# A change to a kernel

A Trainium2 kernel in Tile for eight cores. Each change is traced through the code before it is run; then its result is given, and at the end why.

## The inputs

From the reference program:

~~~python
kernel_name = 'mk_prb_d1_jaxref_r8_989fe9'
_drawn_inputs = setup_float32
def setup_float32(seed: int=0):
    np.random.seed(seed)
    _w = jnp.asarray
    def _L0_attn_setup():
        import jax, jax.numpy as jnp
        import numpy as np
        H = 16
        TOPK_RATIO = 0.05
        LN_EPS = 1e-05
        def _layernorm(t, gamma, beta):
            mu = t.mean(-1, keepdims=True)
            var = t.var(-1, keepdims=True)
            return (t - mu) * jax.lax.rsqrt(var + LN_EPS) * gamma + beta
        key = jax.random.key(0)
        ks = jax.random.split(key, 4)
        B, N, C = (2, 256, 128)
        x = jax.random.normal(ks[0], (B, N, C), dtype=jnp.float32)
        Wqkv = jax.random.normal(ks[1], (3 * C, C), dtype=jnp.float32) * (1.0 / np.sqrt(C))
        Wproj = jax.random.normal(ks[2], (C, C), dtype=jnp.float32) * (1.0 / np.sqrt(C))
        return {'x': x, 'Wqkv': Wqkv, 'bqkv': jnp.zeros((3 * C,), jnp.float32), 'q_gamma': jnp.ones((C // H,), jnp.float32), 'q_beta': jnp.zeros((C // H,), jnp.float32), 'k_gamma': jnp.ones((C // H,), jnp.float32), 'k_beta': jnp.zeros((C // H,), jnp.float32), 'alpha': jnp.full((H,), 0.5, jnp.float32), 'Wproj': Wproj, 'bproj': jnp.zeros((C,), jnp.float32)}
    _L0_attn_in = _L0_attn_setup()
    def _L0_ffn_setup():
        import jax, jax.numpy as jnp
        import numpy as np
        NUM_OPS, B, T, D = (8, 8, 64, 128)
        key = jax.random.key(0)
        k1, k2, k3, k4 = jax.random.split(key, 4)
        x = jax.random.normal(k1, (B, T, D), dtype=jnp.float32)
        W = jax.random.normal(k2, (NUM_OPS, D, D), dtype=jnp.float32) * 0.02
        b = jnp.zeros((NUM_OPS, D), dtype=jnp.float32)
        logits = 0.001 * jax.random.normal(k3, (NUM_OPS,), dtype=jnp.float32)
        u = jax.random.uniform(k4, (NUM_OPS,), dtype=jnp.float32, minval=1e-06, maxval=1.0 - 1e-06)
        return {'x': x, 'W': W, 'b': b, 'logits': logits, 'u': u}
    _L0_ffn_in = _L0_ffn_setup()
    _d = {'L0_attn_x': _L0_attn_in['x'], 'L0_attn_Wqkv': _L0_attn_in['Wqkv'], 'L0_attn_bqkv': _L0_attn_in['bqkv'], 'L0_attn_q_gamma': _L0_attn_in['q_gamma'], 'L0_attn_q_beta': _L0_attn_in['q_beta'], 'L0_attn_k_gamma': _L0_attn_in['k_gamma'], 'L0_attn_k_beta': _L0_attn_in['k_beta'], 'L0_attn_alpha': _L0_attn_in['alpha'], 'L0_attn_Wproj': _L0_attn_in['Wproj'], 'L0_attn_bproj': _L0_attn_in['bproj'], 'L0_ffn_W': _L0_ffn_in['W'], 'L0_ffn_b': _L0_ffn_in['b'], 'L0_ffn_logits': _L0_ffn_in['logits'], 'L0_ffn_u': _L0_ffn_in['u']}
    _x0 = _d['L0_attn_x']
    _d['L0_attn_x'] = jax.random.normal(jax.random.fold_in(jax.random.key(0), 1), (32, 256, 128), dtype=_x0.dtype)
    del _x0
    return _d
def setup_float32(seed=0):
    import zlib
    import numpy as np
    out = dict(_drawn_inputs(seed))
    spreads = {'L0_attn_bqkv': (0.0, 0.1),
     'L0_attn_q_gamma': (1.0, 0.2),
     'L0_attn_q_beta': (0.0, 0.1),
     'L0_attn_k_gamma': (1.0, 0.2),
     'L0_attn_k_beta': (0.0, 0.8),
     'L0_attn_alpha': (0.5, 0.6),
     'L0_attn_bproj': (0.0, 0.1),
     'L0_ffn_b': (0.0, 0.1)}
    factors = {}
    for name, (base, spread) in spreads.items():
        noise = np.random.default_rng([zlib.crc32(name.encode()), seed]).standard_normal(out[name].shape)
        drawn = base * np.exp(spread * noise) if base else spread * noise
        out[name] = jnp.asarray(drawn.astype(out[name].dtype))
    for name, factor in factors.items():
        out[name] = (out[name] * factor).astype(out[name].dtype)
    return out
def setup_inputs():
    return {k: jnp.asarray(v).astype(jnp.bfloat16) for k, v in setup_float32(0).items()}
~~~

## The kernel

This version passes the check below.

~~~python
import numpy as np
import ml_dtypes
import concourse.bass as bass
from concourse import mybir
F32, F16, BF16 = mybir.dt.float32, mybir.dt.float16, mybir.dt.bfloat16
ALU = mybir.AluOpType
AF = mybir.ActivationFunctionType
AX = mybir.AxisListType
NB = 4
SCALE = 1.0 / float(np.sqrt(8.0))
EPS = 1e-5
def input_shard_spec():
    return {"L0_attn_x": (("core_a", "core_b", "hbm"), None, None)}
def kernel(tc, ins, outs):
    nc = tc.nc
    V, A, G, T, S = nc.vector, nc.scalar, nc.gpsimd, nc.tensor, nc.sync
    x, out = ins["L0_attn_x"], outs[0]
    blk = (np.arange(128)[:, None] // 8 == np.arange(128)[None, :] // 8).astype(np.float32)
    eye = np.eye(128, dtype=np.float32)
    c16 = nc.inline_tensor(np.concatenate([eye, eye - blk / 8, blk], 1).astype(np.float16), name="c16")
    c32 = nc.inline_tensor((blk / 8).astype(np.float32), name="c32")
    pad = np.zeros((128, 2, 4, 32), np.float32)
    for j in range(4):
        pad[:, 0, j, 8 * j:8 * j + 8] = 1.0
        pad[:, 1, j, 8 * j:8 * j + 8] = 2e-8
    cbf = nc.inline_tensor(pad.reshape(128, 256).astype(ml_dtypes.bfloat16), name="cbf")
    io8 = nc.inline_tensor(np.tile(np.arange(8, dtype=np.float32), (128, 1)), name="io8")
    def dram_ap(t, off, ap):
        base = t[tuple(slice(None) for _ in t.shape)]
        return bass.AP(base.tensor, base.offset + off, ap)
    with (
        tc.sbuf_pool(name="const", bufs=1) as cp,
        tc.sbuf_pool(name="batch", bufs=2) as bp,
        tc.sbuf_pool(name="work", bufs=4) as wp,
        tc.psum_pool(name="ps", bufs=1) as pp,
    ):
        A.preload_act_table_set("natural_log_exp_and_others")
        xts = []
        for b in range(NB):
            xt = cp.tile([128, 2, 128], BF16, name=f"xt{b}")
            xts.append(xt)
        S.dma_start(out=xts[0][:], in_=x[0].rearrange("(p t) c -> p t c", t=2))
        k16 = cp.tile([128, 3, 128], F16, name="k16")
        A.dma_start(out=k16[:], in_=c16[:, :].rearrange("p (a b) -> p a b", a=3))
        ident, cmat, bmask = k16[:, 0, :], k16[:, 1, :], k16[:, 2, :]
        wq = cp.tile([128, 3, 128], BF16, name="wq")
        S.dma_start(out=wq[:], in_=ins["L0_attn_Wqkv"].rearrange("(s o) c -> o s c", s=3))
        bavg = cp.tile([128, 128], F32, name="bavg")
        A.dma_start(out=bavg[:], in_=c32[:, :])
        bqk = cp.tile([128, 2], BF16, name="bqk")
        S.dma_start(out=bqk[:], in_=dram_ap(ins["L0_attn_bqkv"], 0, [[1, 128], [128, 2]]))
        gbb = cp.tile([128, 4], BF16, name="gbb")
        for i, nm in enumerate(("L0_attn_q_gamma", "L0_attn_k_gamma", "L0_attn_q_beta", "L0_attn_k_beta")):
            (S if i % 2 else A).dma_start(out=gbb[:, i:i + 1], in_=dram_ap(ins[nm], 0, [[0, 16], [1, 8], [1, 1]]))
        for b in range(1, NB):
            S.dma_start(out=xts[b][:], in_=x[b].rearrange("(p t) c -> p t c", t=2))
        onesp = cp.tile([128, 2, 4, 32], BF16, name="onesp")
        S.dma_start(out=onesp[:], in_=cbf[:, :].rearrange("p (a j c) -> p a j c", a=2, j=4))
        bv = cp.tile([128, 128], BF16, name="bv")
        S.dma_start(out=bv[:], in_=dram_ap(ins["L0_attn_bqkv"], 256, [[0, 128], [1, 128]]))
        wp_ = cp.tile([128, 128], BF16, name="wp_")
        S.dma_start(out=wp_[:], in_=ins["L0_attn_Wproj"][:, :])
        wb = cp.tile([128, 8, 256], BF16, name="wb")
        S.dma_start(out=wb[:, :, 0:128], in_=ins["L0_ffn_W"].rearrange("n d e -> d n e"))
        A.dma_start(out=wb[:, :, 128:256], in_=dram_ap(ins["L0_ffn_b"], 0, [[0, 128], [128, 8], [1, 128]]))
        bpr = cp.tile([128, 128], BF16, name="bpr")
        S.dma_start(out=bpr[:], in_=dram_ap(ins["L0_attn_bproj"], 0, [[0, 128], [1, 128]]))
        alb = cp.tile([128, 1], BF16, name="alb")
        A.dma_start(out=alb[:], in_=dram_ap(ins["L0_attn_alpha"], 0, [[1, 16], [0, 8], [1, 1]]))
        lu = cp.tile([128, 2, 8], BF16, name="lu")
        S.dma_start(out=lu[:, 0, :], in_=dram_ap(ins["L0_ffn_logits"], 0, [[0, 128], [1, 8]]))
        A.dma_start(out=lu[:, 1, :], in_=dram_ap(ins["L0_ffn_u"], 0, [[0, 128], [1, 8]]))
        iota = cp.tile([128, 8], F32, name="iota")
        A.dma_start(out=iota[:], in_=io8[:, :])
        epst = cp.tile([128, 1], F32, name="epst")
        V.memset(epst[:], EPS)
        gb = cp.tile([128, 4], F32, name="gb")
        V.tensor_copy(gb[:], gbb[:])
        KP = [cp.tile([128, 4, 256], F16, name=f"KP{b}") for b in range(NB)]
        QP = [cp.tile([128, 4, 256], F16, name=f"QP{b}") for b in range(NB)]
        for b in range(NB):
            G.memset(KP[b][:], 1.0)
        QTM = [cp.tile([128, 2, 4, 4, 32], F16, name=f"QTM{b}") for b in range(2)]
        VP = [cp.tile([128, 2, 16, 32], BF16, name=f"VP{b}") for b in range(2)]
        VS = [cp.tile([128, 2, 132], BF16, name=f"VS{b}") for b in range(2)]
        for b in range(2):
            G.memset(QTM[b][:], 0.0)
            G.memset(VP[b][:], 0.0)
            G.memset(VS[b][:], 1.0)
        pw = pp.tile([128, 512], F32, name="ms", tag="ms", bufs=2)
        T.matmul(pw[:, 0:128], lhsT=wq[:, 0, :], rhs=cmat, start=True, stop=True)
        T.matmul(pw[:, 128:256], lhsT=wq[:, 1, :], rhs=cmat, start=True, stop=True)
        T.matmul(pw[:, 256:384], lhsT=wq[:, 2, :], rhs=ident, start=True, stop=True)
        T.matmul(pw[:, 384:386], lhsT=cmat, rhs=bqk[:], start=True, stop=True)
        wqk = cp.tile([128, 256], F16, name="wqk")
        A.copy(out=wqk[:], in_=pw[:, 0:256])
        wv = cp.tile([128, 128], BF16, name="wv")
        A.copy(out=wv[:], in_=pw[:, 256:384])
        bqc = cp.tile([128, 2], F32, name="bqc")
        A.copy(out=bqc[:], in_=pw[:, 384:386])
        late = {}
        def late_consts():
            pw2 = pp.tile([128, 512], F32, name="ms", tag="ms", bufs=2)
            T.matmul(pw2[:, 0:128], lhsT=wp_[:], rhs=ident, start=True, stop=True)
            wpt = cp.tile([128, 128], BF16, name="wpt")
            A.copy(out=wpt[:], in_=pw2[:, 0:128])
            al = cp.tile([128, 6], F32, name="al")
            A.activation(al[:, 0:1], alb[:], AF.Abs)
            A.activation(al[:, 1:2], al[:, 0:1], AF.Exp, scale=-1.0)
            A.activation(al[:, 2:3], alb[:], AF.Sign)
            V.tensor_scalar(al[:, 1:2], al[:, 1:2], 1.0, None, op0=ALU.add)
            V.reciprocal(al[:, 3:4], al[:, 1:2])
            V.tensor_scalar(al[:, 3:4], al[:, 3:4], -0.5, None, op0=ALU.add)
            V.tensor_tensor(al[:, 3:4], al[:, 3:4], al[:, 2:3], op=ALU.mult)
            V.tensor_scalar(al[:, 4:5], al[:, 3:4], 0.5, None, op0=ALU.add)
            V.tensor_scalar(al[:, 5:6], al[:, 3:4], -1.0, 0.5, op0=ALU.mult, op1=ALU.add)
            lm = cp.tile([128, 8], F32, name="lm")
            V.max(out=lm[:], in_=lu[:, 0, :])
            el = cp.tile([128, 8], F32, name="el")
            A.activation(el[:], lu[:, 0, :], AF.Exp, bias=lm[:, 0:1], scale=-1.0)
            lnu = cp.tile([128, 8], F32, name="lnu")
            A.activation(lnu[:], lu[:, 1, :], AF.Ln)
            sc = cp.tile([128, 8], F32, name="sc")
            V.tensor_tensor(sc[:], el[:], lnu[:], op=ALU.mult)
            sm = cp.tile([128, 8], F32, name="sm")
            V.max(out=sm[:], in_=sc[:])
            si = cp.tile([128, 8], mybir.dt.uint32, name="si")
            V.max_index(out=si[:], in_max=sm[:], in_values=sc[:])
            sif = cp.tile([128, 1], F32, name="sif")
            V.tensor_copy(sif[:], si[:, 0:1])
            oh = cp.tile([128, 8], F32, name="oh")
            V.tensor_scalar(oh[:], iota[:], sif[:], None, op0=ALU.is_equal)
            wsel = cp.tile([128, 256], F32, name="wsel")
            wtmp = cp.tile([128, 256], F32, name="wtmp")
            G.tensor_scalar(wsel[:], wb[:, 0, :], oh[:, 0:1], 1.0, op0=ALU.mult, op1=ALU.mult)
            for i in range(1, 8):
                G.tensor_scalar(wtmp[:], wb[:, i, :], oh[:, i:i + 1], 1.0, op0=ALU.mult, op1=ALU.mult)
                G.tensor_tensor(wsel[:], wsel[:], wtmp[:], op=ALU.add)
            wf = cp.tile([128, 128], BF16, name="wf")
            G.tensor_copy(wf[:], wsel[:, 0:128])
            bsum = cp.tile([128, 128], F32, name="bsum")
            G.tensor_tensor(bsum[:], wsel[:, 128:256], bpr[:], op=ALU.add)
            late.update(wpt=wpt, wf=wf, bsum=bsum, a=al[:, 4:5], na=al[:, 5:6])
        st = {}
        def prologue(b):
            xt = xts[b]
            bs = bp.tile([128, 2, 6], F32, name="bs")
            mv = bp.tile([128, 2, 2], F32, name="mv")
            for t in range(2):
                V.bn_stats(out=bs[:, t, :], in_=xt[:, t, :])
                V.bn_aggr(out=mv[:, t, :], in_=bs[:, t, :])
            rs = bp.tile([128, 2], F32, name="rs")
            A.activation(rs[:], mv[:, :, 1], AF.Ln, bias=epst[:])
            A.activation(rs[:], rs[:], AF.Exp, scale=-0.5)
            nm = bp.tile([128, 2], F32, name="nm")
            V.scalar_tensor_tensor(nm[:], mv[:, :, 0], -1.0, rs[:], op0=ALU.mult, op1=ALU.mult)
            xn = bp.tile([128, 2, 128], F16, name="xn")
            pt = pp.tile([128, 2, 128], F16, name="pt", tag="ms", bufs=2)
            xnT = bp.tile([128, 256], F16, name="xnT")
            for t in range(2):
                V.tensor_scalar(xn[:, t, :], xt[:, t, :], rs[:, t:t + 1], nm[:, t:t + 1], op0=ALU.mult, op1=ALU.add)
                T.transpose(pt[:, t, :], xn[:, t, :], ident)
            A.copy(out=xnT[:], in_=pt[:])
            pq = pp.tile([128, 2, 256], F32, name="pq", tag="ms", bufs=2)
            for i in range(2):
                T.matmul(pq[:, i, :], lhsT=wqk[:, 128 * i:128 * i + 128], rhs=xnT[:], start=True, stop=True)
            sq = bp.tile([128, 2, 256], F32, name="sq")
            for i in range(2):
                A.activation(sq[:, i, :], pq[:, i, :], AF.Square, bias=bqc[:, i:i + 1])
            pv = pp.tile([128, 2, 256], F32, name="pv", tag="ms", bufs=2)
            T.matmul(pv[:], lhsT=bavg[:], rhs=sq[:], start=True, stop=True)
            rq = bp.tile([128, 2, 256], F32, name="rq")
            A.activation(rq[:], pv[:], AF.Ln, bias=epst[:])
            A.activation(rq[:], rq[:], AF.Exp, scale=-0.5)
            qn = bp.tile([128, 2, 256], F32, name="qn")
            qk = bp.tile([128, 2, 256], F16, name="qk")
            for i in range(2):
                V.scalar_tensor_tensor(qn[:, i, :], pq[:, i, :], bqc[:, i:i + 1], rq[:, i, :], op0=ALU.add, op1=ALU.mult)
                G.tensor_scalar(qk[:, i, :], qn[:, i, :], gb[:, i:i + 1], gb[:, 2 + i:3 + i], op0=ALU.mult, op1=ALU.add)
                dst = (QP if i == 0 else KP)[b]
                for g in range(4):
                    for j in range(4):
                        (S if j % 2 else A).dma_start(out=dst[32 * g:32 * g + 8, j, :], in_=qk[32 * g + 8 * j:32 * g + 8 * j + 8, i, :])
            ptk = pp.tile([128, 2, 2, 128], F16, name="ptk", tag="ms", bufs=2)
            for t in range(2):
                for i in range(2):
                    T.transpose(ptk[:, t, i, :], qk[:, i, 128 * t:128 * t + 128], ident)
            qtm = QTM[b % 2]
            for t in range(2):
                A.copy(out=qtm[:, t, :, :, 0:8].rearrange("p j g d -> p g j d"),
                       in_=ptk[:, t, 0, :].rearrange("p (g j d) -> p g j d", g=4, j=4))
            mx = bp.tile([128, 64], F32, name="mx")
            tk = ptk[:].rearrange("p t i (h d) -> p (t i h) d", d=8)
            V.tensor_reduce(mx[:], tk, axis=AX.X, op=ALU.max)
            ls = bp.tile([128, 64, 8], F16, name="ls")
            V.tensor_tensor(ls[:], tk, mx[:].unsqueeze(2).to_broadcast([128, 64, 8]), op=ALU.subtract)
            ex = bp.tile([128, 2, 2, 128], F16, name="ex")
            A.activation(ex[:], ls[:].rearrange("p (t i h) d -> p t i (h d)", t=2, i=2), AF.Exp)
            sk = bp.tile([128, 2, 16], F32, name="sk")
            V.tensor_reduce(sk[:], ex[:, :, 1, :].rearrange("p t (h d) -> p t h d", d=8), axis=AX.X, op=ALU.add)
            V.reciprocal(sk[:], sk[:])
            kf = bp.tile([128, 2, 16, 8], F16, name="kf")
            for t in range(2):
                G.tensor_tensor(kf[:, t], ex[:, t, 1, :].rearrange("p (h d) -> p h d", d=8),
                                sk[:, t, :].unsqueeze(2).to_broadcast([128, 16, 8]), op=ALU.mult)
            pvv = pp.tile([128, 2, 128], F32, name="pvv", tag="ms", bufs=2)
            for t in range(2):
                T.matmul(pvv[:, t, :], lhsT=xnT[:, 128 * t:128 * t + 128], rhs=wv[:], start=True, stop=True)
            vs, vp = VS[b % 2], VP[b % 2]
            for t in range(2):
                V.tensor_tensor(vs[:, t, 0:128], pvv[:, t, :], bv[:], op=ALU.add)
                a = vp[:, t]
                dst = bass.AP(a.tensor, a.offset, [list(a.ap[0]), [128, 4], [40, 4], [1, 8]])
                G.tensor_copy(dst, vs[:, t, 0:128].rearrange("p (g j d) -> p g j d", g=4, j=4))
            pkv = pp.tile([128, 132], F32, name="pkv", tag="ms", bufs=2)
            for t in range(2):
                T.matmul(pkv[:, 0:129], lhsT=kf[:, t].rearrange("p h d -> p (h d)"), rhs=vs[:, t, 0:129], start=(t == 0), stop=(t == 1))
            kvb = bp.tile([128, 128], BF16, name="kvb")
            V.tensor_tensor(kvb[:], pkv[:, 0:128], bmask, op=ALU.mult)
            ks = bp.tile([128, 1], F32, name="ks")
            V.tensor_scalar(ks[:], pkv[:, 128:129], 1e-6, None, op0=ALU.add)
            ksb = bp.tile([128, 128], F16, name="ksb")
            V.tensor_scalar(ksb[:], bmask, ks[:], None, op0=ALU.mult)
            pe = pp.tile([128, 2, 128], F16, name="pe", tag="ms", bufs=2)
            for t in range(2):
                T.transpose(pe[:, t, :], ex[:, t, 0, :], ident)
            eqT = bp.tile([128, 256], F16, name="eqT")
            A.copy(out=eqT[:], in_=pe[:])
            pl = pp.tile([128, 2, 256], F32, name="pl", tag="ms", bufs=2)
            T.matmul(pl[:, 0, :], lhsT=kvb[:], rhs=eqT[:], start=True, stop=True)
            T.matmul(pl[:, 1, :], lhsT=ksb[:], rhs=eqT[:], start=True, stop=True)
            rl = bp.tile([128, 256], F32, name="rl")
            A.activation(rl[:], pl[:, 1, :], AF.Ln)
            A.activation(rl[:], rl[:], AF.Exp, scale=-1.0)
            ol = bp.tile([128, 256], F32, name="ol")
            V.scalar_tensor_tensor(ol[:], pl[:, 0, :], late["na"], rl[:], op0=ALU.mult, op1=ALU.mult)
            xr = bp.tile([128, 2, 128], F32, name="xr")
            for t in range(2):
                G.tensor_tensor(xr[:, t, :], xt[:, t, :], late["bsum"][:], op=ALU.add)
            st[b] = dict(xnT=xnT, ol=ol, xr=xr, vp=vp)
        def unit(b, j):
            qp, kp, qtm = QP[b], KP[b], QTM[b % 2]
            m8 = wp.tile([128, 2, 4, 16], F32, name="m8")
            for g in range(4):
                ps = pp.tile([128, 2, 256], F32, name="sc", tag="sc", bufs=3)
                s2 = wp.tile([128, 2, 256], F32, name="s2")
                for t in range(2):
                    T.matmul(ps[:, t, :], lhsT=qp[32 * g:32 * g + 8, j, 128 * t:128 * t + 128],
                             rhs=kp[32 * g:32 * g + 8, j, :], start=True, stop=True)
                for t in range(2):
                    V.max(out=m8[:, t, g, 0:8], in_=ps[:, t, :])
                for t in range(2):
                    V.match_replace(out=s2[:, t, :], in_to_replace=m8[:, t, g, 0:8], in_values=ps[:, t, :], imm_value=-3.0e38)
                for t in range(2):
                    V.max(out=m8[:, t, g, 8:16], in_=s2[:, t, :])
            v1, v12, v13 = m8[:, :, :, 0], m8[:, :, :, 11], m8[:, :, :, 12]
            q8 = qtm[:, :, j, :, 8]
            q9 = qtm[:, :, j, :, 9]
            q10 = qtm[:, :, j, :, 10]
            mg = wp.tile([128, 2, 4], F32, name="mg")
            A.activation(mg[:], v1, AF.Abs, scale=4e-6)
            G.tensor_scalar(q8, v1, -1.0, 1.0, op0=ALU.mult, op1=ALU.mult)
            u = wp.tile([128, 2, 4], F32, name="u")
            G.tensor_tensor(u[:], v12, v13, op=ALU.add)
            G.tensor_scalar(u[:], u[:], -0.5, 0.0, op0=ALU.mult, op1=ALU.add)
            G.tensor_tensor(u[:], u[:], mg[:], op=ALU.add)
            G.tensor_tensor(u[:], u[:], q8, op=ALU.subtract)
            G.tensor_copy(q9, u[:])
            G.tensor_tensor(q10, u[:], q9, op=ALU.subtract)
            pqa = pp.tile([128, 2, 128], F16, name="pqa", tag="ms", bufs=2)
            for t in range(2):
                T.transpose(pqa[:, t, :], qtm[:, t, j].rearrange("p g r -> p (g r)"), ident)
            qa = wp.tile([128, 256], F16, name="qa", bufs=2)
            A.copy(out=qa[:], in_=pqa[:])
            if j == 0:
                st[b]["av"] = pp.tile([128, 2, 256], F32, name="av", tag="av", bufs=1)
            av = st[b]["av"]
            es = []
            for g in range(4):
                pE = pp.tile([128, 2, 256], F32, name="st", tag="st", bufs=2)
                for mh in range(2):
                    T.matmul(pE[:, mh, :], lhsT=kp[32 * g:32 * g + 9, j, 128 * mh:128 * mh + 128],
                             rhs=qa[32 * g:32 * g + 9, :], start=True, stop=True)
                e = wp.tile([128, 2, 256], F16, name="e", bufs=8)
                A.activation(e[:], pE[:], AF.Exp, scale=SCALE)
                pT = pp.tile([128, 2, 256], F32, name="st", tag="st", bufs=2)
                for mh in range(2):
                    T.matmul(pT[:, mh, :], lhsT=kp[32 * g:32 * g + 11, j, 128 * mh:128 * mh + 128],
                             rhs=qa[32 * g:32 * g + 11, :], start=True, stop=True)
                sg = wp.tile([128, 2, 256], F16, name="sg", bufs=6)
                A.activation(sg[:], pT[:], AF.Sign)
                em = wp.tile([128, 2, 256], F16, name="em", bufs=8)
                G.tensor_tensor(em[:], e[:], sg[:], op=ALU.mult)
                es.append((e, em))
            for mh in range(2):
                for (which, src, slot) in (("v", 0, 0), ("v", 1, 0), ("o", 0, 1), ("o", 1, 1), ("z", 0, 1)):
                    for g in range(4):
                        h = 4 * g + j
                        lhsT = st[b]["vp"][:, mh, h, :] if which == "v" else onesp[:, 0 if which == "o" else 1, j, :]
                        first = j == 0 and mh == 0 and which == "v" and src == 0
                        last = j == 3 and mh == 1 and (which, src) in (("v", 1), ("z", 0))
                        T.matmul(av[32 * g:32 * g + 32, slot, :], lhsT=lhsT, rhs=es[g][src][:, mh, :],
                                 start=first, stop=last, skip_group_check=True)
        def epilogue(b):
            s = st[b]
            av = s["av"]
            rd = bp.tile([128, 256], F32, name="rd")
            A.activation(rd[:], av[:, 1, :], AF.Ln)
            A.activation(rd[:], rd[:], AF.Exp, scale=-1.0)
            o1 = bp.tile([128, 256], F32, name="o1")
            V.scalar_tensor_tensor(o1[:], av[:, 0, :], late["a"], rd[:], op0=ALU.mult, op1=ALU.mult)
            oT = bp.tile([128, 256], BF16, name="oT")
            G.tensor_tensor(oT[:], o1[:], s["ol"][:], op=ALU.add)
            pf = pp.tile([128, 2, 128], F32, name="pf", tag="ms", bufs=2)
            for t in range(2):
                T.matmul(pf[:, t, :], lhsT=s["xnT"][:, 128 * t:128 * t + 128], rhs=late["wf"][:], start=True, stop=False)
                T.matmul(pf[:, t, :], lhsT=oT[:, 128 * t:128 * t + 128], rhs=late["wpt"][:], start=False, stop=True)
            fin = bp.tile([128, 2, 128], BF16, name="fin")
            V.tensor_tensor(fin[:], pf[:], s["xr"][:], op=ALU.add)
            every = cp.tile([128, 8, 256], BF16, name=f"every{b}")
            with tc.collective(replica_groups=[list(range(8))], shared_outs=[every[:]], sems=1) as cc:
                (recv,) = cc.sems
                cc.remote_dma_broadcast_einops(every[:], fin[:].rearrange("p t c -> p (t c)"), remote_sem=recv, repeat="R p f -> S p R f")
                cc.wait_inc(recv, 16, acquire=[every[:]])
            S.dma_start(out=out.rearrange("(r b) (p t) c -> b p r (t c)", b=NB, t=2)[b], in_=every[:])
        late_consts()
        prologue(0)
        for b in range(NB):
            unit(b, 0)
            unit(b, 1)
            if b + 1 < NB:
                prologue(b + 1)
            unit(b, 2)
            unit(b, 3)
            epilogue(b)
~~~

## The check

Each version is built for the chip and then run in the instruction-level simulator with its race detector on. The run must end, and the outputs must be finite and agree with the reference within bounds. A version can fail by a data race, a semaphore race, a deadlock, NaN or inf, wrong values, a read of memory that it has not written, or a refusal by the build. The simulator fills memory that was never written with NaN and refuses most reads of bytes that still belong to an earlier tile. Tile gives a tile its slot at its first write; tiles of one tag take their slots in the order in which the code first writes them, while other ready work may be reordered; a deadlock over slots is found when the kernel is built. The race detector takes semaphore waits and drains, with what follows from them, as order. Queue order serves between TensorE's matmuls and transposes, except in the row-tile case below; on another engine it does not order a compute instruction's write after an earlier compute instruction's read, whatever the distance. It also counts as data races, when nothing orders them, two engines on one PSUM bank and 32-partition quadrant, reads included; two matmuls from different row tiles of one tiling mode into one bank and quadrant; and two Pool instructions in which different Q7 cores both read or both write the same 16 partitions, the cores being counted from each operand's start partition. A wait on an engine's compute instruction covers its earlier compute instructions. Most reads of SBUF or PSUM bytes last written under another tensor's name are refused, padding included.

## Change 1, to the kernel above

~~~diff
--- before.py
+++ after.py
@@ -104,22 +104,27 @@
             T.matmul(pw2[:, 0:128], lhsT=wp_[:], rhs=ident, start=True, stop=True)
             wpt = cp.tile([128, 128], BF16, name="wpt")
             A.copy(out=wpt[:], in_=pw2[:, 0:128])
+            yield
             al = cp.tile([128, 6], F32, name="al")
             A.activation(al[:, 0:1], alb[:], AF.Abs)
             A.activation(al[:, 1:2], al[:, 0:1], AF.Exp, scale=-1.0)
             A.activation(al[:, 2:3], alb[:], AF.Sign)
+            yield
             V.tensor_scalar(al[:, 1:2], al[:, 1:2], 1.0, None, op0=ALU.add)
             V.reciprocal(al[:, 3:4], al[:, 1:2])
             V.tensor_scalar(al[:, 3:4], al[:, 3:4], -0.5, None, op0=ALU.add)
             V.tensor_tensor(al[:, 3:4], al[:, 3:4], al[:, 2:3], op=ALU.mult)
             V.tensor_scalar(al[:, 4:5], al[:, 3:4], 0.5, None, op0=ALU.add)
             V.tensor_scalar(al[:, 5:6], al[:, 3:4], -1.0, 0.5, op0=ALU.mult, op1=ALU.add)
+            late.update(wpt=wpt, a=al[:, 4:5], na=al[:, 5:6])
+            yield
             lm = cp.tile([128, 8], F32, name="lm")
             V.max(out=lm[:], in_=lu[:, 0, :])
             el = cp.tile([128, 8], F32, name="el")
             A.activation(el[:], lu[:, 0, :], AF.Exp, bias=lm[:, 0:1], scale=-1.0)
             lnu = cp.tile([128, 8], F32, name="lnu")
             A.activation(lnu[:], lu[:, 1, :], AF.Ln)
+            yield
             sc = cp.tile([128, 8], F32, name="sc")
             V.tensor_tensor(sc[:], el[:], lnu[:], op=ALU.mult)
             sm = cp.tile([128, 8], F32, name="sm")
@@ -130,61 +135,77 @@
             V.tensor_copy(sif[:], si[:, 0:1])
             oh = cp.tile([128, 8], F32, name="oh")
             V.tensor_scalar(oh[:], iota[:], sif[:], None, op0=ALU.is_equal)
+            yield
             wsel = cp.tile([128, 256], F32, name="wsel")
             wtmp = cp.tile([128, 256], F32, name="wtmp")
             G.tensor_scalar(wsel[:], wb[:, 0, :], oh[:, 0:1], 1.0, op0=ALU.mult, op1=ALU.mult)
             for i in range(1, 8):
+                yield
                 G.tensor_scalar(wtmp[:], wb[:, i, :], oh[:, i:i + 1], 1.0, op0=ALU.mult, op1=ALU.mult)
                 G.tensor_tensor(wsel[:], wsel[:], wtmp[:], op=ALU.add)
             wf = cp.tile([128, 128], BF16, name="wf")
             G.tensor_copy(wf[:], wsel[:, 0:128])
             bsum = cp.tile([128, 128], F32, name="bsum")
             G.tensor_tensor(bsum[:], wsel[:, 128:256], bpr[:], op=ALU.add)
-            late.update(wpt=wpt, wf=wf, bsum=bsum, a=al[:, 4:5], na=al[:, 5:6])
+            late.update(wf=wf, bsum=bsum)
         st = {}
+        every = [cp.tile([128, 8, 256], BF16, name=f"every{b}") for b in range(NB)]
         def prologue(b):
+            s = st[b] = {}
             xt = xts[b]
             bs = bp.tile([128, 2, 6], F32, name="bs")
             mv = bp.tile([128, 2, 2], F32, name="mv")
             for t in range(2):
                 V.bn_stats(out=bs[:, t, :], in_=xt[:, t, :])
+            for t in range(2):
                 V.bn_aggr(out=mv[:, t, :], in_=bs[:, t, :])
+            yield
             rs = bp.tile([128, 2], F32, name="rs")
             A.activation(rs[:], mv[:, :, 1], AF.Ln, bias=epst[:])
             A.activation(rs[:], rs[:], AF.Exp, scale=-0.5)
+            yield
             nm = bp.tile([128, 2], F32, name="nm")
             V.scalar_tensor_tensor(nm[:], mv[:, :, 0], -1.0, rs[:], op0=ALU.mult, op1=ALU.mult)
             xn = bp.tile([128, 2, 128], F16, name="xn")
+            for t in range(2):
+                V.tensor_scalar(xn[:, t, :], xt[:, t, :], rs[:, t:t + 1], nm[:, t:t + 1], op0=ALU.mult, op1=ALU.add)
+            yield
             pt = pp.tile([128, 2, 128], F16, name="pt", tag="ms", bufs=2)
-            xnT = bp.tile([128, 256], F16, name="xnT")
-            for t in range(2):
-                V.tensor_scalar(xn[:, t, :], xt[:, t, :], rs[:, t:t + 1], nm[:, t:t + 1], op0=ALU.mult, op1=ALU.add)
+            xnT = s["xnT"] = bp.tile([128, 256], F16, name="xnT", bufs=4)
+            for t in range(2):
                 T.transpose(pt[:, t, :], xn[:, t, :], ident)
             A.copy(out=xnT[:], in_=pt[:])
+            yield
             pq = pp.tile([128, 2, 256], F32, name="pq", tag="ms", bufs=2)
             for i in range(2):
                 T.matmul(pq[:, i, :], lhsT=wqk[:, 128 * i:128 * i + 128], rhs=xnT[:], start=True, stop=True)
             sq = bp.tile([128, 2, 256], F32, name="sq")
             for i in range(2):
                 A.activation(sq[:, i, :], pq[:, i, :], AF.Square, bias=bqc[:, i:i + 1])
+            yield
             pv = pp.tile([128, 2, 256], F32, name="pv", tag="ms", bufs=2)
             T.matmul(pv[:], lhsT=bavg[:], rhs=sq[:], start=True, stop=True)
             rq = bp.tile([128, 2, 256], F32, name="rq")
             A.activation(rq[:], pv[:], AF.Ln, bias=epst[:])
             A.activation(rq[:], rq[:], AF.Exp, scale=-0.5)
+            yield
             qn = bp.tile([128, 2, 256], F32, name="qn")
             qk = bp.tile([128, 2, 256], F16, name="qk")
             for i in range(2):
                 V.scalar_tensor_tensor(qn[:, i, :], pq[:, i, :], bqc[:, i:i + 1], rq[:, i, :], op0=ALU.add, op1=ALU.mult)
                 G.tensor_scalar(qk[:, i, :], qn[:, i, :], gb[:, i:i + 1], gb[:, 2 + i:3 + i], op0=ALU.mult, op1=ALU.add)
-                dst = (QP if i == 0 else KP)[b]
+            yield
+            for j in range(4):
                 for g in range(4):
-                    for j in range(4):
-                        (S if j % 2 else A).dma_start(out=dst[32 * g:32 * g + 8, j, :], in_=qk[32 * g + 8 * j:32 * g + 8 * j + 8, i, :])
+                    for i in range(2):
+                        dst = (QP if i == 0 else KP)[b]
+                        eng = S if (b or (g + i) % 2 == 0) else A
+                        eng.dma_start(out=dst[32 * g:32 * g + 8, j, :], in_=qk[32 * g + 8 * j:32 * g + 8 * j + 8, i, :])
             ptk = pp.tile([128, 2, 2, 128], F16, name="ptk", tag="ms", bufs=2)
             for t in range(2):
                 for i in range(2):
                     T.transpose(ptk[:, t, i, :], qk[:, i, 128 * t:128 * t + 128], ident)
+            yield
             qtm = QTM[b % 2]
             for t in range(2):
                 A.copy(out=qtm[:, t, :, :, 0:8].rearrange("p j g d -> p g j d"),
@@ -192,29 +213,35 @@
             mx = bp.tile([128, 64], F32, name="mx")
             tk = ptk[:].rearrange("p t i (h d) -> p (t i h) d", d=8)
             V.tensor_reduce(mx[:], tk, axis=AX.X, op=ALU.max)
+            yield
             ls = bp.tile([128, 64, 8], F16, name="ls")
             V.tensor_tensor(ls[:], tk, mx[:].unsqueeze(2).to_broadcast([128, 64, 8]), op=ALU.subtract)
             ex = bp.tile([128, 2, 2, 128], F16, name="ex")
             A.activation(ex[:], ls[:].rearrange("p (t i h) d -> p t i (h d)", t=2, i=2), AF.Exp)
+            yield
             sk = bp.tile([128, 2, 16], F32, name="sk")
             V.tensor_reduce(sk[:], ex[:, :, 1, :].rearrange("p t (h d) -> p t h d", d=8), axis=AX.X, op=ALU.add)
             V.reciprocal(sk[:], sk[:])
+            pvv = pp.tile([128, 2, 128], F32, name="pvv", tag="ms", bufs=2)
+            for t in range(2):
+                T.matmul(pvv[:, t, :], lhsT=xnT[:, 128 * t:128 * t + 128], rhs=wv[:], start=True, stop=True)
+            yield
             kf = bp.tile([128, 2, 16, 8], F16, name="kf")
             for t in range(2):
                 G.tensor_tensor(kf[:, t], ex[:, t, 1, :].rearrange("p (h d) -> p h d", d=8),
                                 sk[:, t, :].unsqueeze(2).to_broadcast([128, 16, 8]), op=ALU.mult)
-            pvv = pp.tile([128, 2, 128], F32, name="pvv", tag="ms", bufs=2)
-            for t in range(2):
-                T.matmul(pvv[:, t, :], lhsT=xnT[:, 128 * t:128 * t + 128], rhs=wv[:], start=True, stop=True)
             vs, vp = VS[b % 2], VP[b % 2]
             for t in range(2):
                 V.tensor_tensor(vs[:, t, 0:128], pvv[:, t, :], bv[:], op=ALU.add)
+            yield
+            for t in range(2):
                 a = vp[:, t]
                 dst = bass.AP(a.tensor, a.offset, [list(a.ap[0]), [128, 4], [40, 4], [1, 8]])
                 G.tensor_copy(dst, vs[:, t, 0:128].rearrange("p (g j d) -> p g j d", g=4, j=4))
             pkv = pp.tile([128, 132], F32, name="pkv", tag="ms", bufs=2)
             for t in range(2):
                 T.matmul(pkv[:, 0:129], lhsT=kf[:, t].rearrange("p h d -> p (h d)"), rhs=vs[:, t, 0:129], start=(t == 0), stop=(t == 1))
+            yield
             kvb = bp.tile([128, 128], BF16, name="kvb")
             V.tensor_tensor(kvb[:], pkv[:, 0:128], bmask, op=ALU.mult)
             ks = bp.tile([128, 1], F32, name="ks")
@@ -226,110 +253,151 @@
                 T.transpose(pe[:, t, :], ex[:, t, 0, :], ident)
             eqT = bp.tile([128, 256], F16, name="eqT")
             A.copy(out=eqT[:], in_=pe[:])
+            yield
             pl = pp.tile([128, 2, 256], F32, name="pl", tag="ms", bufs=2)
             T.matmul(pl[:, 0, :], lhsT=kvb[:], rhs=eqT[:], start=True, stop=True)
             T.matmul(pl[:, 1, :], lhsT=ksb[:], rhs=eqT[:], start=True, stop=True)
             rl = bp.tile([128, 256], F32, name="rl")
             A.activation(rl[:], pl[:, 1, :], AF.Ln)
             A.activation(rl[:], rl[:], AF.Exp, scale=-1.0)
-            ol = bp.tile([128, 256], F32, name="ol")
+            yield
+            ol = s["ol"] = bp.tile([128, 256], F32, name="ol", bufs=3)
             V.scalar_tensor_tensor(ol[:], pl[:, 0, :], late["na"], rl[:], op0=ALU.mult, op1=ALU.mult)
-            xr = bp.tile([128, 2, 128], F32, name="xr")
-            for t in range(2):
-                G.tensor_tensor(xr[:, t, :], xt[:, t, :], late["bsum"][:], op=ALU.add)
-            st[b] = dict(xnT=xnT, ol=ol, xr=xr, vp=vp)
-        def unit(b, j):
-            qp, kp, qtm = QP[b], KP[b], QTM[b % 2]
-            m8 = wp.tile([128, 2, 4, 16], F32, name="m8")
-            for g in range(4):
-                ps = pp.tile([128, 2, 256], F32, name="sc", tag="sc", bufs=3)
-                s2 = wp.tile([128, 2, 256], F32, name="s2")
-                for t in range(2):
-                    T.matmul(ps[:, t, :], lhsT=qp[32 * g:32 * g + 8, j, 128 * t:128 * t + 128],
-                             rhs=kp[32 * g:32 * g + 8, j, :], start=True, stop=True)
-                for t in range(2):
-                    V.max(out=m8[:, t, g, 0:8], in_=ps[:, t, :])
-                for t in range(2):
-                    V.match_replace(out=s2[:, t, :], in_to_replace=m8[:, t, g, 0:8], in_values=ps[:, t, :], imm_value=-3.0e38)
-                for t in range(2):
-                    V.max(out=m8[:, t, g, 8:16], in_=s2[:, t, :])
+        U = {}
+        def scores(u, g):
+            b, j = divmod(u, 4)
+            qp, kp = QP[b], KP[b]
+            if g == 0:
+                U[u] = dict(m8=wp.tile([128, 2, 4, 16], F32, name="m8"), es=[])
+            ps = U[u]["ps", g] = pp.tile([128, 2, 256], F32, name="sc", tag="sc", bufs=2)
+            for t in range(2):
+                T.matmul(ps[:, t, :], lhsT=qp[32 * g:32 * g + 8, j, 128 * t:128 * t + 128],
+                         rhs=kp[32 * g:32 * g + 8, j, :], start=True, stop=True)
+        def topk(u, g):
+            ps, m8 = U[u].pop(("ps", g)), U[u]["m8"]
+            s2 = wp.tile([128, 2, 256], F32, name="s2")
+            for t in range(2):
+                V.max(out=m8[:, t, g, 0:8], in_=ps[:, t, :])
+            for t in range(2):
+                V.match_replace(out=s2[:, t, :], in_to_replace=m8[:, t, g, 0:8], in_values=ps[:, t, :], imm_value=-3.0e38)
+            for t in range(2):
+                V.max(out=m8[:, t, g, 8:16], in_=s2[:, t, :])
+        def stats(u):
+            b, j = divmod(u, 4)
+            m8, qtm = U[u]["m8"], QTM[b % 2]
             v1, v12, v13 = m8[:, :, :, 0], m8[:, :, :, 11], m8[:, :, :, 12]
-            q8 = qtm[:, :, j, :, 8]
-            q9 = qtm[:, :, j, :, 9]
-            q10 = qtm[:, :, j, :, 10]
+            q8, q9, q10 = (qtm[:, :, j, :, r] for r in (8, 9, 10))
             mg = wp.tile([128, 2, 4], F32, name="mg")
             A.activation(mg[:], v1, AF.Abs, scale=4e-6)
             G.tensor_scalar(q8, v1, -1.0, 1.0, op0=ALU.mult, op1=ALU.mult)
-            u = wp.tile([128, 2, 4], F32, name="u")
-            G.tensor_tensor(u[:], v12, v13, op=ALU.add)
-            G.tensor_scalar(u[:], u[:], -0.5, 0.0, op0=ALU.mult, op1=ALU.add)
-            G.tensor_tensor(u[:], u[:], mg[:], op=ALU.add)
-            G.tensor_tensor(u[:], u[:], q8, op=ALU.subtract)
-            G.tensor_copy(q9, u[:])
-            G.tensor_tensor(q10, u[:], q9, op=ALU.subtract)
-            pqa = pp.tile([128, 2, 128], F16, name="pqa", tag="ms", bufs=2)
+            w = wp.tile([128, 2, 4], F32, name="w")
+            G.tensor_tensor(w[:], v12, v13, op=ALU.add)
+            G.tensor_scalar(w[:], w[:], -0.5, 0.0, op0=ALU.mult, op1=ALU.add)
+            G.tensor_tensor(w[:], w[:], mg[:], op=ALU.add)
+            G.tensor_tensor(w[:], w[:], q8, op=ALU.subtract)
+            G.tensor_copy(q9, w[:])
+            G.tensor_tensor(q10, w[:], q9, op=ALU.subtract)
+        def stats_t(u):
+            b, j = divmod(u, 4)
+            qtm = QTM[b % 2]
+            pqa = pp.tile([128, 2, 128], F16, name="pqa", tag="pqa", bufs=1)
             for t in range(2):
                 T.transpose(pqa[:, t, :], qtm[:, t, j].rearrange("p g r -> p (g r)"), ident)
-            qa = wp.tile([128, 256], F16, name="qa", bufs=2)
+            qa = U[u]["qa"] = wp.tile([128, 256], F16, name="qa", bufs=2)
             A.copy(out=qa[:], in_=pqa[:])
-            if j == 0:
+        def weights(u, g, last):
+            b, j = divmod(u, 4)
+            kp, qa = KP[b], U[u]["qa"]
+            pE = pp.tile([128, 2, 256], F32, name="st", tag="st", bufs=2)
+            for mh in range(2):
+                T.matmul(pE[:, mh, :], lhsT=kp[32 * g:32 * g + 9, j, 128 * mh:128 * mh + 128],
+                         rhs=qa[32 * g:32 * g + 9, :], start=True, stop=True)
+            e = wp.tile([128, 2, 256], F16, name="e", bufs=12)
+            A.activation(e[:], pE[:], AF.Exp, scale=SCALE)
+            pT = pp.tile([128, 2, 256], F32, name="st", tag="st", bufs=2)
+            for mh in range(2):
+                T.matmul(pT[:, mh, :], lhsT=kp[32 * g:32 * g + 11, j, 128 * mh:128 * mh + 128],
+                         rhs=qa[32 * g:32 * g + 11, :], start=True, stop=True)
+            sg = wp.tile([128, 2, 256], F16, name="sg", bufs=6)
+            A.activation(sg[:], pT[:], AF.Sign)
+            em = wp.tile([128, 2, 256], F16, name="em", bufs=12)
+            (V if last else G).tensor_tensor(em[:], e[:], sg[:], op=ALU.mult)
+            U[u]["es"].append((e, em))
+        def av_mm(u, mh):
+            b, j = divmod(u, 4)
+            if j == 0 and mh == 0:
                 st[b]["av"] = pp.tile([128, 2, 256], F32, name="av", tag="av", bufs=1)
-            av = st[b]["av"]
-            es = []
-            for g in range(4):
-                pE = pp.tile([128, 2, 256], F32, name="st", tag="st", bufs=2)
-                for mh in range(2):
-                    T.matmul(pE[:, mh, :], lhsT=kp[32 * g:32 * g + 9, j, 128 * mh:128 * mh + 128],
-                             rhs=qa[32 * g:32 * g + 9, :], start=True, stop=True)
-                e = wp.tile([128, 2, 256], F16, name="e", bufs=8)
-                A.activation(e[:], pE[:], AF.Exp, scale=SCALE)
-                pT = pp.tile([128, 2, 256], F32, name="st", tag="st", bufs=2)
-                for mh in range(2):
-                    T.matmul(pT[:, mh, :], lhsT=kp[32 * g:32 * g + 11, j, 128 * mh:128 * mh + 128],
-                             rhs=qa[32 * g:32 * g + 11, :], start=True, stop=True)
-                sg = wp.tile([128, 2, 256], F16, name="sg", bufs=6)
-                A.activation(sg[:], pT[:], AF.Sign)
-                em = wp.tile([128, 2, 256], F16, name="em", bufs=8)
-                G.tensor_tensor(em[:], e[:], sg[:], op=ALU.mult)
-                es.append((e, em))
-            for mh in range(2):
-                for (which, src, slot) in (("v", 0, 0), ("v", 1, 0), ("o", 0, 1), ("o", 1, 1), ("z", 0, 1)):
-                    for g in range(4):
-                        h = 4 * g + j
-                        lhsT = st[b]["vp"][:, mh, h, :] if which == "v" else onesp[:, 0 if which == "o" else 1, j, :]
-                        first = j == 0 and mh == 0 and which == "v" and src == 0
-                        last = j == 3 and mh == 1 and (which, src) in (("v", 1), ("z", 0))
-                        T.matmul(av[32 * g:32 * g + 32, slot, :], lhsT=lhsT, rhs=es[g][src][:, mh, :],
-                                 start=first, stop=last, skip_group_check=True)
-        def epilogue(b):
+            av, es = st[b]["av"], U[u]["es"]
+            for (which, src, slot) in (("v", 0, 0), ("v", 1, 0), ("o", 0, 1), ("o", 1, 1), ("z", 0, 1)):
+                for g in range(4):
+                    h = 4 * g + j
+                    lhsT = VP[b % 2][:, mh, h, :] if which == "v" else onesp[:, 0 if which == "o" else 1, j, :]
+                    first = j == 0 and mh == 0 and which == "v" and src == 0
+                    last = j == 3 and mh == 1 and (which, src) in (("v", 1), ("z", 0))
+                    T.matmul(av[32 * g:32 * g + 32, slot, :], lhsT=lhsT, rhs=es[g][src][:, mh, :],
+                             start=first, stop=last, skip_group_check=True)
+        def epilogue(b, cc):
             s = st[b]
             av = s["av"]
             rd = bp.tile([128, 256], F32, name="rd")
             A.activation(rd[:], av[:, 1, :], AF.Ln)
             A.activation(rd[:], rd[:], AF.Exp, scale=-1.0)
+            yield
             o1 = bp.tile([128, 256], F32, name="o1")
             V.scalar_tensor_tensor(o1[:], av[:, 0, :], late["a"], rd[:], op0=ALU.mult, op1=ALU.mult)
             oT = bp.tile([128, 256], BF16, name="oT")
-            G.tensor_tensor(oT[:], o1[:], s["ol"][:], op=ALU.add)
+            (V if b == NB - 1 else G).tensor_tensor(oT[:], o1[:], s["ol"][:], op=ALU.add)
+            yield
+            xr = bp.tile([128, 2, 128], F32, name="xr")
+            for t in range(2):
+                G.tensor_tensor(xr[:, t, :], xts[b][:, t, :], late["bsum"][:], op=ALU.add)
             pf = pp.tile([128, 2, 128], F32, name="pf", tag="ms", bufs=2)
             for t in range(2):
                 T.matmul(pf[:, t, :], lhsT=s["xnT"][:, 128 * t:128 * t + 128], rhs=late["wf"][:], start=True, stop=False)
                 T.matmul(pf[:, t, :], lhsT=oT[:, 128 * t:128 * t + 128], rhs=late["wpt"][:], start=False, stop=True)
+            yield
             fin = bp.tile([128, 2, 128], BF16, name="fin")
-            V.tensor_tensor(fin[:], pf[:], s["xr"][:], op=ALU.add)
-            every = cp.tile([128, 8, 256], BF16, name=f"every{b}")
-            with tc.collective(replica_groups=[list(range(8))], shared_outs=[every[:]], sems=1) as cc:
-                (recv,) = cc.sems
-                cc.remote_dma_broadcast_einops(every[:], fin[:].rearrange("p t c -> p (t c)"), remote_sem=recv, repeat="R p f -> S p R f")
-                cc.wait_inc(recv, 16, acquire=[every[:]])
-            S.dma_start(out=out.rearrange("(r b) (p t) c -> b p r (t c)", b=NB, t=2)[b], in_=every[:])
-        late_consts()
-        prologue(0)
-        for b in range(NB):
-            unit(b, 0)
-            unit(b, 1)
-            if b + 1 < NB:
-                prologue(b + 1)
-            unit(b, 2)
-            unit(b, 3)
-            epilogue(b)
+            V.tensor_tensor(fin[:], pf[:], xr[:], op=ALU.add)
+            yield
+            cc.remote_dma_broadcast_einops(every[b][:], fin[:].rearrange("p t c -> p (t c)"), remote_sem=cc.sems[b], repeat="R p f -> S p R f")
+            cc.wait_inc(cc.sems[b], 16, acquire=[every[b][:]])
+            S.dma_start(out=out.rearrange("(r b) (p t) c -> b p r (t c)", b=NB, t=2)[b], in_=every[b][:])
+        NU = 4 * NB
+        LB, LV = 6, 12
+        with (
+            tc.manual_schedule(),
+            tc.collective(replica_groups=[list(range(8))], shared_outs=[e[:] for e in every], sems=NB) as cc,
+        ):
+            pro0 = prologue(0)
+            for _ in range(8):
+                next(pro0)
+            gens = [late_consts(), pro0]
+            scores(0, 0)
+            for i in range(4 * NU + LV + 2):
+                u, g = divmod(i, 4)
+                if i + 1 < 4 * NU:
+                    scores(*divmod(i + 1, 4))
+                if i < 4 * NU:
+                    topk(u, g)
+                if g == 0 and 1 <= u <= NU:
+                    stats(u - 1)
+                if g == 1 and 1 <= u <= NU:
+                    stats_t(u - 1)
+                if 0 <= i - LB < 4 * NU:
+                    weights(*divmod(i - LB, 4), last=i >= 4 * NU)
+                k = i - LV + 2
+                if k >= 0 and k % 4 in (0, 1) and k // 4 < NU:
+                    av_mm(k // 4, k % 4)
+                    if k % 16 == 13:
+                        gens.append(epilogue(k // 16, cc))
+                        continue
+                if i % 16 == 5 and i // 16 + 1 < NB:
+                    gens.append(prologue(i // 16 + 1))
+                for gen in list(gens):
+                    for _ in range(2 if i < 5 else 1):
+                        if next(gen, 1) is not None:
+                            gens.remove(gen)
+                            break
+            for gen in gens:
+                for _ in gen:
+                    pass
~~~

### Trace

1. Hunks in order.
- `late_consts` becomes a generator. `late.update` is split: `wpt`, `a`, `na` early, `wf`, `bsum` at the end.
- `every` is created up front: four tiles of [128, 8, 256] BF16.
- `prologue` becomes a generator. `xnT` gets bufs=4 and `ol` bufs=3; the DMA order and queues into `QP`/`KP` change; `pvv` moves earlier; `xr` leaves for the epilogue.
- `unit` is split into `scores`, `topk`, `stats`, `stats_t`, `weights`, `av_mm`. Tag "sc" goes 3→2, `pqa` gets its own tag with bufs=1, `e`/`em` go 8→12, and the last `em` products move to V.
- `epilogue` becomes a generator using `cc.sems[b]`.
- The driver loop runs under `tc.manual_schedule()` and one collective with `sems=NB`.

2. PSUM space. Tags: ms 2, sc 2, st 2, pqa 1, av 1, which is 8 banks. The largest tile is 2 x 256 fp32 = 2 KiB, one bank. It fits exactly. SBUF grows mainly by 8 KiB for `e`/`em`; the named tiles stay far below 208 KiB.

3. `late` before use? `pro0` takes 8 steps first, ending at the `ptk` transposes. For i=0..3 each generator takes two steps, `late_consts` first. `a`/`na` are set in its third segment (i=1). `pro0` reads `late["na"]` in segment 16, at i=3. `late_consts` has 13 segments: ten by i=4, the last at i=7. `wf` and `bsum` are first read in epilogue segment 3, at i=26. Every key exists in time.

4. `QP`/`KP` and the queue indices. `scores(0,0)` follows `pro0` segment 8, which issues all 32 DMAs. `prologue(1)` starts at i=5 and reaches segment 8 at i=12; `scores(4,0)` is called at i=15. The new loop nest still covers each (j, g, i) once, and `qk` is complete beforehand. `KP` rows 8..10 hold the `G.memset(KP[b][:], 1.0)` value, as `32*g+11` needs.

5. Score tiles with two slots. Trip i calls `scores(i+1)` and then `topk(i)`. The tile for i+1 takes the slot of i-1, whose `topk` reads were issued on the previous trip. At i=63 no further score is called; `topk(15,3)` is last. U[u] is created at g=0 before any use.

6. `stats`, `qa`, `weights`. `stats(0)` is at i=4, after `topk(0,3)` at i=3. `stats_t(0)` is at i=5, `weights(0,0)` at i=6. For unit u, `qa` is read from i=4u+6 to 4u+9; `stats_t(u+1)` comes at 4u+9 and uses the second slot. The last are `stats(15)` at 64, `stats_t(15)` at 65 and `weights(15,3)` at 69.

7. `e`/`em` and `av`. k = i-10. `av_mm(u,0)` is at i=4u+10, one trip after `weights(u,3)`; `av_mm(u,1)` is at 4u+11, when at most six pairs are live against 12. `av` has one slot: `epilogue(0)` is appended at i=23, reads `av[:, 1]` at 24 and `av[:, 0]` at 25, and `av_mm(4,0)` first writes the next `av` at 26. The release comes first in the code. `start` is true only for src 0, slot 0, once per quadrant, and its clear covers the bank; slot 1 then overwrites on clear bits. The Trainium skill's PSUM page gives that rule per bank and quadrant.

8. Double-buffered constants. `QTM[0]` is last read for b=0 at i=17; `prologue(2)` writes it from about i=30. `VP[0]` is last read at i=23 and rewritten by `prologue(2)` segment 13, about i=34. `ol` of b=1 is written at i=20 while b=0's is read at 25; three slots hold both. `xnT` has one slot per batch.

9. Tag "ms" where generators overlap. `prologue(2)` runs segments 1, 2 at i=21, 22; `continue` skips 23; segment 3 is at 24 and segment 4 (`pt`) at 25. At 26 it writes `pq`, and `epilogue(0)`, later in the list, writes `pf`. At 27 segment 6 writes `pv`, then epilogue segment 4 issues `fin`, the reader of `pf`. Could `pv` lack a slot? `pq` is held until segment 7 and `pf` until `fin`, and `fin` is printed after the `pv` matmul. So `pv` waits on a later line.

10. Is that a cycle? `fin` is on V; `pv` is on TensorE. `fin` needs `pf`, whose matmuls precede `pv` on TensorE, and `xr` from G, issued at i=26. On V, nothing stands between `topk` of trip 27 and `fin`; that `topk` needs `scores` from trip 26, also ahead of `pv`. ACT's `rq` waits on `pv`, but `fin` needs nothing from it. With queues kept per engine, `fin` runs, frees the bank, and `pv` proceeds. What remains is whether `tc.manual_schedule()` fixes one order across engines for slot allocation; its code is not printed. `prologue(3)` with `epilogue(1)` repeats the pattern at i=43.

11. Other "ms" overlaps. At i=0 `pw2` comes after `ptk`; `pv` has been read by then, and `pw2` is read in its own segment. `pvv`, `pkv`, `pe`, `pl` each find the older tile already read. `epilogue(3)` starts at i=72 with no prologue beside it.

12. Collective. Each batch has its own `cc.sems[b]` and its own `every[b]`, and waits for 16 as in the older form, so one batch's increments cannot meet another's wait. All cores issue the four broadcasts in the same order. Does S block later work in a circle? A receive wait at i=28 may hold S before `prologue(2)`'s DMAs at 29, but it needs only peers' broadcasts, issued from the same point of the same program. `fin` has two slots: `fin` of b=2 reuses b=0's, and the broadcast is a recorded reader of that tile.

13. Operands. The last `em` and `oT` on V are all-SBUF and start at partition 0, so no pair of inputs differs in quadrant. `xr` on G reads SBUF only. `bn_aggr` now follows both `bn_stats` calls, with its bytes written.

14. Weighing. Values, first writes and semaphores all close. The riskiest new access is the `pv` write into an "ms" slot while `pf` awaits `fin`; it closes through `V.tensor_tensor(fin[:], pf[:], xr[:], op=ALU.add)`, which depends on nothing after `pv`. If the builder demanded release strictly earlier in the code, it would be a slot deadlock. The engine-by-engine trace shows no cycle, so the forecast is a pass, with deadlock as the main alternative.

Verdict before the run: it passes the check (chance of passing: 64 in 100).

### Result

The version passed the check.

## Why change 1 passed

A near version deadlocked:

~~~text
concourse.bass_interp.DeadlockException: Deadlock detected!
Tile xnT_1256 (needed by I-1259, InstTensorCopy from kernel.py::177) is waiting for a slot of tag 'xnT' (without tag= or offset=, a tile's tag is its name) of pool 'batch' (bufs=2); all of that tag's slots are held by xnT_209, xnT_533.
If the tiles on a line above must be live at the same time, raise bufs= for their tag or give some of them another tag.
Core 0, ins I-1278, InstActivation from kernel.py::316 deadlocked waiting for instruction I-1259, InstTensorCopy from kernel.py::177 to start in instruction I-1278
[cut]
~~~

From that version to this one:

~~~diff
--- before.py
+++ after.py
@@ -172,5 +172,5 @@
             yield
             pt = pp.tile([128, 2, 128], F16, name="pt", tag="ms", bufs=2)
-            xnT = s["xnT"] = bp.tile([128, 256], F16, name="xnT")
+            xnT = s["xnT"] = bp.tile([128, 256], F16, name="xnT", bufs=4)
             for t in range(2):
                 T.transpose(pt[:, t, :], xn[:, t, :], ident)
@@ -262,5 +262,5 @@
             A.activation(rl[:], rl[:], AF.Exp, scale=-1.0)
             yield
-            ol = s["ol"] = bp.tile([128, 256], F32, name="ol")
+            ol = s["ol"] = bp.tile([128, 256], F32, name="ol", bufs=3)
             V.scalar_tensor_tensor(ol[:], pl[:, 0, :], late["na"], rl[:], op0=ALU.mult, op1=ALU.mult)
         U = {}
~~~

The change starts a new prologue before the old batch's epilogue has finished, so `xnT` could easily have run out of slots. `prologue(2)` is appended at i=21 and misses i=23, where `continue` skips the generators. Its fourth segment, which fills `xnT`, therefore falls at i=25. `epilogue(0)` is appended at i=23, and its third segment, `lhsT=s["xnT"][:, 128 * t:128 * t + 128]`, falls at i=26. At i=25 batches 0, 1 and 2 all need a live `xnT`; `bufs=4` holds them.

With the pool's two slots the near version stopped: `xnT_1256` waits while `xnT_209` and `xnT_533` hold the slots, likely those of batches 0 and 1. The cycle in the code is likely this: at i=26 `prologue(2)` is stepped first, so its `pq` matmuls, which read the new `xnT`, stand on TensorE ahead of the `pf` matmuls that would free batch 0's slot. The message adds that an activation, I-1278, waits for the copy I-1259 to start.

The deciding rule comes from the message: tiles that must be live together need that many slots. By this count `ol` never has more than two live (batch 2's at i=37, batch 0's read at i=25), so `xnT` alone needed the change (the separate case is not run).

On a chip. No chip run of this version is shown, and a pass in the simulator leaves that open.

The trace in hindsight. Step 8's "`xnT` has one slot per batch" decides it, but the step does not trace the three tiles live at i=25. Step 14 instead ranks the `pv` slot as the riskiest access; the near run broke on `xnT`.

Step 12's "A receive wait at i=28 may hold S" holds in effect, but not through `cc.wait_inc`, which executes nothing and holds no engine by default. It is `S.dma_start`, which reads `every[b]`, that waits for the count, and that wait stands on S ahead of the DMAs of i=29.

Step 10 rested on the unprinted code of `tc.manual_schedule()`. The pass settles that doubt for the build of this kernel: `pv` finds a slot although `fin` is printed after it. The other numbers recount correctly.

To carry over. When batch stages become interleaved generators, count for each tag the trip of the new batch's first write and of the oldest batch's last read, and compare the tiles live at once with `bufs`.
